# A change to a kernel

A Trainium2 kernel in Tile. Each change is traced through the code before it is run; then its result is given, and at the end why.

## The inputs

From the reference program:

~~~python
kernel_name = 'mk_gnn_resnorm_d1_gnn_r8_2b60a8'
~~~

The reference program's inputs, by name, type and shape:

~~~text
x: float32 [1250, 512]
src: int32 [40000]
dst: int32 [40000]
edge_attr_3: float32 [40000, 3]
edge_weight: float32 [40000]
L0_gnn_W1: float32 [128, 128]
L0_gnn_b1: float32 [128]
L0_gnn_W2: float32 [20, 384]
L0_gnn_b2: float32 [384]
L0_gnn_W3: float32 [128, 384]
L0_gnn_b3: float32 [384]
L0_gnn_U: float32 [128, 128]
L0_gnn_V: float32 [128, 128]
L0_gnn_Wu1: float32 [256, 128]
L0_gnn_bu1: float32 [128]
L0_gnn_Wu2: float32 [128, 384]
L0_gnn_bu2: float32 [384]
~~~

## The kernel

This version passes the check below. Parts that the changes do not touch are left out, as marked.

~~~python
import math
from contextlib import ExitStack
import numpy as np
import concourse.bass as bass
import concourse.tile as tile
from concourse import mybir
from concourse._compat import with_exitstack
F32 = mybir.dt.float32
F16 = mybir.dt.float16
BF16 = mybir.dt.bfloat16
F32R = mybir.dt.float32r
I32 = mybir.dt.int32
AF = mybir.ActivationFunctionType
ALU = mybir.AluOpType
AX = mybir.AxisListType
PSUM = bass.MemoryType.PSUM
P = 128
C = 128
V = 3 * C
R_CUT = 1.4415
N_RBF = 20
EPS = 1e-05
MAGIC = 12582912.0
TWO_PI = float(np.nextafter(np.float32(2.0 * math.pi), np.float32(0.0)))
NORM = 0.5 * math.sqrt(2.0 / R_CUT)
FEAT = 32
BIAS_ROWS = 33
CHUNK = 512
# ... lines 29 to 35 stand in the diff
REACH = GSPAN - SHARE + WIN
# ... lines 37 to 42 stand in the diff
LAG = 2
def by_component(ap):
    return ap.rearrange("p (k c) -> p k c", k=3)
class Shared:
    pass
@with_exitstack
def gnn_resnorm(
    ctx: ExitStack,
    tc: tile.TileContext,
    x: bass.AP,
    src: bass.AP,
    dst: bass.AP,
    edge_attr: bass.AP,
    edge_weight: bass.AP,
    w1: bass.AP,
    b1: bass.AP,
    w2: bass.AP,
    b2: bass.AP,
    w3: bass.AP,
    b3: bass.AP,
    u: bass.AP,
    v: bass.AP,
    wu1: bass.AP,
    bu1: bass.AP,
# ... lines 67 to 69 left out
):
# ... lines 71 to 73 left out
    NB = -(-n_nodes // P)
    tail = n_nodes - (NB - 1) * P
    NCH = -(-n_edges // CHUNK)
    NGR = -(-NCH // CPG)
    NCP = NGR * CPG
    sh = Shared()
    sh.x, sh.src, sh.dst, sh.edge_attr, sh.edge_weight, sh.out = (
        x, src, dst, edge_attr, edge_weight, out,
    )
    sh.n_nodes, sh.width, sh.n_edges, sh.NB, sh.tail = n_nodes, width, n_edges, NB, tail
    sh.NCH, sh.NGR, sh.NCP = NCH, NGR, NCP
    const = ctx.enter_context(tc.tile_pool(name="const", bufs=1))
    fields = ctx.enter_context(tc.tile_pool(name="fields", bufs=1))
# ... lines 87 to 100 left out
    sh.load_edges, sh.unfilled = load_edges, full // 32 * 32
    def numbers(shape, pattern, base, step, name):
        t = const.tile(shape, F32, name=name)
        nc.gpsimd.iota(
            t, pattern=pattern, base=base, channel_multiplier=step,
# ... lines 106 to 108 left out
    inside = SHARE * (NCP - 1) - MARGIN
    assert all(0 <= inside - (SHARE * c - MARGIN) < WIN for c in range(full, NCP))
# ... lines 111 to 113 left out
    sh.store = const.tile([P, NB * width * 3 // 2], F32, name="store")
    sh.xt = sh.store[:, : NB * width].rearrange("p (b f) -> p b f", f=width)
    last = n_nodes + MARGIN - (NB - 1) * P
    warm = const.tile([P, 1], F32, name="warm")
    nc.vector.memset(warm, 0.0)
    nc.vector.memset(sh.xt[last // 32 * 32 :, NB - 1, :], 0.0)
# ... lines 120 to 129 left out
    part = numbers([P, 1], [[0, 1]], 0, 1, "part")
# ... lines 131 to 138 left out
    sh.w1_sb, sh.w3_sb, sh.b3_sb = room[:C, :C], room[:C, C : C + V], room[0:1, C + V : C + 2 * V]
    sh.h_t = room[:C, C + 2 * V : C + 2 * V + NB * P]
    nc.sync.dma_start(sh.w1_sb, w1)
    sh.b1_sb = load(nc.sync, b1.rearrange("(p o) -> p o", o=1), [C, 1], "b1_sb")
# ... lines 143 to 145 left out
    for row in (0, BIAS_ROWS - 1):
        to = bias_f[row : row + 1, :]
        nc.sync.dma_start(to[:, :V], b3.rearrange("(o f) -> o f", o=1))
        nc.sync.dma_start(
            to[:, V:].rearrange("o (h c) -> o h c", c=C),
# ... lines 151 to 159 left out
    sh.w2_sb = w2_sb
    sh.u_sb = load(nc.gpsimd, u, [C, C], "u_sb")
    sh.v_sb = load(nc.gpsimd, v, [C, C], "v_sb")
    sh.wu1_sb = load(nc.gpsimd, wu1.rearrange("(h p) f -> p h f", p=C), [C, 2, C], "wu1_sb")
    sh.bu1_sb = load(nc.gpsimd, bu1.rearrange("(p o) -> p o", o=1), [C, 1], "bu1_sb")
    sh.wu2_sb = load(
        nc.gpsimd, wu2.rearrange("p (h c) -> p h c", c=C)[:, first_last, :], [C, 2, C], "wu2_sb"
    )
    sh.b3, sh.bu2 = b3, bu2
# ... lines 169 to 171 left out
    nc.vector.tensor_scalar(
        share, part[:NCP, :], float(SHARE), float(-MARGIN), op0=ALU.mult, op1=ALU.add
# ... lines 174 to 176 left out
    sh.ones_r = const.tile([BIAS_ROWS, P], F32R, name="ones_r")
    nc.vector.tensor_copy(sh.ones_r, ones[:BIAS_ROWS, :])
    nc.vector.tensor_scalar(half_n, half_n, 0.5, None, op0=ALU.mult)
    sh.ones, sh.ident, sh.lane, sh.part, sh.half_n = ones, ident, lane, part, half_n
    row_i = front.tile([P, 1], I32)
    nc.vector.tensor_copy(row_i, part)
    nc.vector.tensor_scalar(row_i, row_i, -WIN, None, op0=ALU.bitwise_and)
    place = front.tile([P, 3], F32)
    nc.vector.tensor_copy(place[:, 2:3], row_i)
    nc.vector.scalar_tensor_tensor(
        place[:, 0:1], place[:, 2:3], float(SHARE - WIN) / WIN, part, op0=ALU.mult, op1=ALU.add
    )
    nc.vector.tensor_scalar(
        place[:, 2:3], place[:, 0:1], float(P - GSPAN), float(-P), op0=ALU.is_ge, op1=ALU.mult
    )
    nc.vector.scalar_tensor_tensor(
        place[:, 1:2], place[:, 0:1], float(GSPAN), place[:, 2:3], op0=ALU.add, op1=ALU.add
    )
    sh.sel = const.tile([P, 2, P], F32, name="sel")
# ... lines 196 to 198 left out
    nc.vector.tensor_scalar(local_r, dst_r, share, None, op0=ALU.subtract)
# ... lines 200 to 203 left out
    nc.vector.tensor_scalar(ends[:, 1:2], ends[:, 1:2], float(WIN - 1), None, op0=ALU.is_gt)
# ... lines 205 to 211 left out
    sh.local = fields.tile([P, NGR, TPC * CPG], F32, name="local")
    sh.weight = fields.tile([P, NGR, TPC * CPG], F32, name="weight")
    sh.attr = fields.tile([P, NGR, TPC * CPG, 3], F32, name="attr")
    sh.src_i = fields.tile([P, NGR, TPC * CPG], I32, name="src_i")
    sh.src_f = fields.tile([P, NGR, TPC * CPG], F32, name="src_f")
    def by_tile(ps, t, col, per, to):
# ... lines 218 to 221 left out
        nc.scalar.copy(
            to.rearrange("p g (i j) -> p i g j", i=TPC),
            tp[:, :, :NCP].rearrange("p i (g j) -> p i g j", j=CPG),
# ... lines 225 to 233 left out
    def inner_layer(s_t, b0, n):
        hp = ps_front.tile([C, 4 * P], F32, name="hp", bufs=2)
        nc.tensor.matmul(hp[:, : n * P], sh.w1_sb, s_t[:, : n * P], start=True, stop=True)
        nc.scalar.activation(
            sh.h_t[:, b0 * P : (b0 + n) * P], hp[:, : n * P], AF.Silu, bias=sh.b1_sb
        )
    sh.by_tile = by_tile
    by_tile(ps_front, local_r, 0, 1, sh.local)
# ... lines 242 to 246 left out
    for s_t, span in zip(s_ts[1:], spans[1:]):
        inner_layer(s_t, *span)
    sh.bias = const.tile([BIAS_ROWS, V + 2 * C], F32R, name="bias")
    nc.vector.tensor_copy(sh.bias, bias_f)
    low_row = slice(BIAS_ROWS - 1, BIAS_ROWS)
    nc.vector.tensor_sub(sh.bias[low_row, :], bias_f[low_row, :], sh.bias[low_row, :])
    sh.table1 = tc.dram_tile([NB * P, V + 2 * C], F32, name="table1")
    sh.table2 = tc.dram_tile([NB * P, width], F32, name="table2")
# ... lines 255 to 260 left out
def places(sh, b):
    low = MARGIN if b == 0 else 0
    return low, min(P, sh.n_nodes + MARGIN - b * P), b * P - MARGIN + low
def by_sixteen(n):
    whole = n // 16 * 16
    return [(first, end) for first, end in ((0, whole), (whole, n)) if end > first]
def load_nodes(engine, sh, to, first, end, cols, at=0):
    low, high, node = places(sh, first)
    if end > first + 1:
        n = P * (end - first)
        engine.dma_start(
            to[:, first - at : end - at, cols],
# ... lines 273 to 275 left out
    for i, j in by_sixteen(high - low):
        engine.dma_start(to[low + i : low + j, first - at, cols], sh.x[node + i : node + j, cols])
def turns(nc, rbf, r, half_n, n):
    ratio = rbf.tile([P, n], F32, name="ratio")
    nc.vector.tensor_scalar(ratio, r, 1.0 / R_CUT, 1.0, op0=ALU.mult, op1=ALU.min)
    turn = rbf.tile([P, n, N_RBF + 1], F32, name="turn")
    nc.vector.tensor_mul(
        turn[:, :, :N_RBF],
        ratio[:, :, None].to_broadcast([P, n, N_RBF]),
        half_n[:, None, :].to_broadcast([P, n, N_RBF]),
    )
    nc.vector.tensor_scalar(turn[:, :, N_RBF], ratio, 0.5, 0.25, op0=ALU.mult, op1=ALU.add)
    whole = rbf.tile([P, n, N_RBF + 1], F32, name="whole")
    nc.vector.tensor_scalar(whole, turn, MAGIC, MAGIC, op0=ALU.add, op1=ALU.subtract)
    nc.vector.tensor_sub(turn, turn, whole)
    return turn
def waves(nc, rbf, turn, n):
    wave = rbf.tile([P, n, N_RBF + 1], F32, name="wave")
    nc.scalar.activation(wave, turn, AF.Sin, scale=TWO_PI)
    return wave
def damp(nc, rbf, r, wave, basis, n):
    inv = rbf.tile([P, n], F32, name="inv")
    nc.vector.reciprocal(inv, r)
    nc.vector.scalar_tensor_tensor(inv, r, R_CUT, inv, op0=ALU.is_lt, op1=ALU.mult)
    cut = rbf.tile([P, n], F32, name="cut")
    nc.vector.tensor_scalar(cut, wave[:, :, N_RBF], NORM, NORM, op0=ALU.mult, op1=ALU.add)
    nc.vector.tensor_mul(cut, cut, inv)
    nc.vector.tensor_mul(
        basis[:, :, :N_RBF],
        wave[:, :, :N_RBF],
        cut[:, :, None].to_broadcast([P, n, N_RBF]),
    )
def second_table(tc, sh):
    nc = tc.nc
    NB, width, x1, ident = sh.NB, sh.width, sh.x1, sh.ident
    with tc.tile_pool(name="upd1", bufs=1) as one, tc.tile_pool(
        name="upd2", bufs=2
    ) as two, tc.tile_pool(name="ps_upd", bufs=1, space=PSUM) as ps_upd:
        vu = one.tile([P, NB, V], F32)
        vv = one.tile([P, NB, V], F32)
        s_t = one.tile([C, NB, P], F32)
        length = one.tile([P, NB, C], F32)
        for b in range(NB):
# ... lines 319 to 323 left out
            nc.scalar.copy(s_t[:, b, :], tp[:, 3, :])
# ... lines 325 to 332 left out
            nc.scalar.copy(vu[:, b, :], vu_p.rearrange("p i c -> p (i c)"))
# ... lines 334 to 339 left out
            nc.scalar.copy(vv[:, b, :], vv_flat)
            square = two.tile([P, V], F32)
            nc.scalar.activation(square, vv_flat, AF.Square)
            nc.vector.tensor_reduce(
                length[:, b, :], square.rearrange("p (c k) -> p c k", k=3), AX.X, ALU.add
            )
        nc.scalar.activation(length, length, AF.Sqrt)
        for b in range(NB):
# ... lines 348 to 355 left out
            nc.scalar.activation(h_t, hp, AF.Silu, bias=sh.bu1_sb)
# ... lines 357 to 364 left out
            nc.vector.tensor_mul(
                row[:, :V].rearrange("p (c k) -> p c k", k=3),
                vu[:, b, :].rearrange("p (c k) -> p c k", k=3),
                s13[:, 0, :, None].to_broadcast([P, C, 3]),
# ... lines 369 to 372 left out
            nc.vector.tensor_reduce(
                dot, prod.rearrange("p (c k) -> p c k", k=3), AX.X, ALU.add
# ... lines 375 to 377 left out
def normalize(tc, sh, pool, row, y, low, high, node):
# ... lines 379 to 383 left out
    scale = pool.tile([P, 1], F32, name="scale")
    nc.vector.tensor_scalar(scale, moments[:, 1:2], EPS, None, op0=ALU.add)
    nc.scalar.activation(scale, scale, AF.Sqrt)
    nc.vector.reciprocal(scale, scale)
    nc.vector.tensor_scalar(
        y, row, moments[:, 0:1], scale, op0=ALU.subtract, op1=ALU.mult
    )
    for i, j in by_sixteen(high - low):
        nc.sync.dma_start(sh.out[node + i : node + j, :], y[low + i : low + j, :])
def first_table(tc, sh):
    nc = tc.nc
    NB = sh.NB
    with tc.tile_pool(name="node1", bufs=1) as one, tc.tile_pool(
        name="node2", bufs=2
    ) as two, tc.tile_pool(name="ps_node", bufs=2, space=PSUM) as ps_node:
        s_t = one.tile([C, NB * P], F32)
        h_t = one.tile([C, NB * P], F32)
        for b0 in range(0, NB, 4):
# ... lines 402 to 409 left out
            nc.scalar.activation(h_t[:, cols], hp[:, : n * P], AF.Silu, bias=sh.b1_sb)
# ... lines 411 to 415 left out
def table_row(nc, sh, pp, b, row):
    nc.scalar.copy(row[:, V:], pp[:, C:])
    nc.vector.tensor_mul(
        row[:, :V].rearrange("p (k c) -> p k c", k=3),
        sh.xt[:, b, :V].rearrange("p (c k) -> p k c", k=3),
        pp[:, None, :C].to_broadcast([P, 3, C]),
    )
    nc.sync.dma_start(sh.table1[b * P : (b + 1) * P, :], row)
def windowed(tc, sh):
    nc = tc.nc
    NB, NGR, NCH, width = sh.NB, sh.NGR, sh.NCH, sh.width
# ... lines 427 to 429 left out
    BANK = 512
    EPG = TPC * CPG
    ROWS = 4
    assert NP == PARTS * LOW and P == 2 * GSPAN and WIN == 2 * SHARE and NGR == 2 * NB
    assert LOW == 2 * P and PARTS * REACH <= BANK and sh.n_nodes + MARGIN <= NP
    def lanes(g, i, j):
        c = g * CPG + j
        if c >= NCH:
            return 0
        n = CHUNK if c < NCH - 1 else last_rows
        return max(0, min(P, n - i * P))
    batches = [(g, i) for g in range(NGR) for i in range(TPC) if lanes(g, i, 0)]
    NT = len(batches)
    def tiles(g, i):
        return [j for j in range(CPG) if lanes(g, i, j)]
    def runs(g, i):
        out = []
        for j in tiles(g, i):
            if out and lanes(g, i, out[-1][-1]) == lanes(g, i, j):
# ... lines 449 to 451 left out
        return [(slice(js[0], js[-1] + 1), len(js), lanes(g, i, js[0])) for js in out]
    def group_rows(g):
        return max(j + 1 for j in range(CPG) if lanes(g, 0, j)) * WIN
    def last_tile(g, j):
        return max(i for i in range(TPC) if lanes(g, i, j))
    resid = tc.dram_tile([NP, width], F32, name="resid")
    counts_scope = ExitStack()
    keep = counts_scope.enter_context(tc.tile_pool(name="keep", bufs=1))
    counts = keep.tile([P, NB, NGR * GSPAN + REACH - GSPAN], F16, name="counts")
    by_group = counts.rearrange("s (p h) n -> s h p n", h=2)
    def table2(b, k):
        if k < 2:
            return sh.xt[:, b, k * width // 2 : (k + 1) * width // 2].bitcast(BF16)
        at = NB * width + b * width // 2
        return sh.store[:, at : at + width // 2].bitcast(BF16)
    with tc.tile_pool(name="msg", bufs=4) as pool, tc.tile_pool(
        name="rbf", bufs=1
    ) as rbf, tc.manual_schedule(), ExitStack() as banks:
        number = pool.tile([P, LOW], F16, name="number", bufs=1)
        nc.gpsimd.iota(
            number, pattern=[[1, LOW]], base=0, channel_multiplier=0,
            allow_small_or_imprecise_dtypes=True,
        )
        turn = pool.tile([P, 2, N_RBF, EPG], F32, name="turn", bufs=1)
        NE = NGR * EPG
        every = sh.weight.rearrange("p g t -> p (g t)")
        inv = pool.tile([P, V], F32, name="vv", bufs=1)[:, :NE]
        ratio = pool.tile([P, NE], F32, name="ratio", bufs=1)
        quarter = pool.tile([P, 1], F32, name="quarter", bufs=1)
# ... lines 481 to 486 stand in the diff
            nc.vector.tensor_scalar(ratio, every, 1.0 / R_CUT, 1.0, op0=ALU.mult, op1=ALU.min)
            nc.vector.memset(quarter, 0.25 * TWO_PI)
            nc.scalar.activation(fade, ratio, AF.Sin, bias=quarter, scale=-0.5 * TWO_PI)
        def fades(part):
            if part == 0:
                nc.vector.reciprocal(inv, every)
                return
# ... lines 494 to 514 stand in the diff
            return ps_work.tile([P, BANK], F32, name="work")
        rows_of, msgs, onehots, turned, hots, spread = {}, {}, {}, {}, {}, {}
        aggs, adjs, ebs, pairs = {}, {}, {}, {}
        def gather(t):
            g, i = batches[t]
            rows_t = pool.tile([P, CPG, V + 2 * C], F32, name="rows_t", bufs=ROWS)
            for j in tiles(g, i):
                n = lanes(g, i, j)
                nc.gpsimd.indirect_dma_start(
                    out=rows_t[:n, j, :],
                    out_offset=None,
                    in_=sh.table1,
                    in_offset=bass.IndirectOffsetOnAxis(
                        ap=sh.src_i[:n, g, i * CPG + j : i * CPG + j + 1], axis=0
                    ),
                )
            rows_of[t] = rows_t
        def make_turns(g, n, part):
            shape = [P, n, N_RBF, EPG]
            args = turn[:, :n].rearrange("p g n t -> p (g n t)")
            if part == 0:
                share = ratio[:, g * EPG : (g + n) * EPG].rearrange("p (g t) -> p g t", t=EPG)
                nc.vector.tensor_mul(
                    turn[:, :n], share[:, :, None, :].to_broadcast(shape),
                    sh.half_n[:, None, :, None].to_broadcast(shape),
                )
            elif part == 1:
                wholes[g] = rbf.tile([P, 2 * N_RBF * EPG], F32, name="whole")[:, : n * N_RBF * EPG]
                nc.vector.tensor_scalar(
                    wholes[g], args, MAGIC, MAGIC, op0=ALU.add, op1=ALU.subtract
                )
            else:
                nc.vector.tensor_sub(args, args, wholes.pop(g))
                nc.scalar.activation(args, args, AF.Sin, scale=TWO_PI)
        wholes = {}
        basis = pool.tile([P, EPG, FEAT], F32, name="basis", bufs=1)
        nc.gpsimd.memset(basis[:, :, N_RBF:], 0.0)
        nc.gpsimd.memset(basis[:, :, N_RBF], 1.0)
        def make_basis(g):
            nc.vector.tensor_mul(
                basis[:, :, :N_RBF],
                turn[:, (g + 1) % 2 if g else 0].rearrange("p n t -> p t n"),
                fade[:, g * EPG : (g + 1) * EPG, None].to_broadcast([P, EPG, N_RBF]),
            )
        def turn_basis(g):
            tp = work()
            for i in range(TPC):
                nc.tensor.transpose(
                    tp[:, i * P : (i + 1) * P],
                    basis[:, i * CPG : (i + 1) * CPG, :].rearrange("p t f -> p (t f)"), ident,
                )
            turned[g] = pool.tile([P, TPC, P], F32, name="basis_t", bufs=2)
            nc.scalar.copy(turned[g].rearrange("p i e -> p (i e)"), tp)
        def make_hot(g):
            hot = pool.tile([P, EPG, WIN], F32, name="hot", bufs=2)
            nc.vector.tensor_tensor(
                hot,
                lane[:, None, :WIN].to_broadcast([P, EPG, WIN]),
                sh.local[:, g, :, None].to_broadcast([P, EPG, WIN]),
                op=ALU.is_equal,
            )
            hots[g] = hot
        def make_spread(g, half):
            if half == 0:
                spread[g] = pool.tile([P, EPG, 3, WIN], F32, name="spread", bufs=2)
            n = EPG // 2
            at = slice(half * n, (half + 1) * n)
            nc.vector.tensor_mul(
                spread[g][:, at],
                hots[g][:, at, None, :].to_broadcast([P, n, 3, WIN]),
                sh.attr[:, g, at, :, None].to_broadcast([P, n, 3, WIN]),
# ... lines 586 to 597 stand in the diff
            eb = ps_work.tile([P, CPG, BANK], F32, name="eb")
            for j in tiles(g, i):
                rows = slice(j * FEAT, j * FEAT + N_RBF + 1)
                nc.tensor.matmul(
                    eb[:, j, :V], turned[g][rows, i, :], sh.w2_sb[rows, :],
                    start=True, stop=True,
                )
            ebs[t] = eb
        def messages(t):
            g, i = batches[t]
            eb, rows_t = ebs.pop(t), rows_of.pop(t)
            msg = pool.tile([P, CPG, V + 2 * C], F32, name="msg", bufs=2)
            for js, n, m in runs(g, i):
                nc.vector.tensor_mul(msg[:m, js, V:], rows_t[:m, js, V:], eb[:m, js, C:V])
                nc.vector.tensor_mul(
                    msg[:m, js, :V].rearrange("p t (k c) -> p t k c", k=3),
                    rows_t[:m, js, :V].rearrange("p t (k c) -> p t k c", k=3),
                    eb[:m, js, None, :C].to_broadcast([m, n, 3, C]),
                )
            msgs[t] = msg
        def make_pair(t):
            g, i = batches[t]
            pair = pool.tile([P, CPG, PARTS * WIN], F16, name="pair", bufs=2)
            for js, n, m in runs(g, i):
                e = g * EPG + i * CPG + js.start
                shape = [m, n, PARTS * WIN // 2, 2]
                nc.vector.tensor_tensor(
                    pair[:m, js, :].rearrange("p t (l h) -> p t l h", h=2),
                    number[:m, : PARTS * WIN].rearrange("p (l h) -> p l h", h=2)[
                        :, None
                    ].to_broadcast(shape),
                    column[:m, e : e + n, None, :].to_broadcast(shape),
                    op=ALU.is_equal,
                )
            pairs[t] = pair
        def add_messages(t):
            g, i = batches[t]
            if i == 0:
                aggs[g] = ps_sum.tile([P, width], F32, name="agg")
            agg, msg, js = aggs[g], msgs.pop(t), tiles(g, i)
            for j in js:
                m = lanes(g, i, j)
                nc.tensor.matmul(
                    agg[j * WIN : (j + 1) * WIN, :], hots[g][:m, i * CPG + j, :],
                    msg[:m, j, :width], start=(i == 0), stop=False, skip_group_check=True,
                )
            for c in range(3):
                for j in js:
                    m = lanes(g, i, j)
                    nc.tensor.matmul(
                        agg[j * WIN : (j + 1) * WIN, c * C : (c + 1) * C],
                        spread[g][:m, i * CPG + j, c, :], msg[:m, j, width:],
                        start=False, stop=(i == last_tile(g, j) and c == 2),
                        skip_group_check=True,
                    )
# ... lines 653 to 671 stand in the diff
                assert rows == P
                sums[g] = pool.tile([P, width], F32, name="sums_0", bufs=1)
                nc.scalar.copy(sums[g], agg)
            else:
                if g + 2 < NGR:
                    assert rows == P
                    sums[g + 2] = pool.tile([P, width], F32, name="sums_1", bufs=2)
                    nc.scalar.copy(sums[g + 2][P - WIN :, :], agg[P - WIN :, :])
                if rows < KEPT:
                    assert rows == P - WIN
# ... lines 682 to 697 stand in the diff
            blk = work()
            for k in range(2):
                nc.tensor.matmul(
                    blk, sh.sel[:, k, :], sums.pop(2 * b + k), start=(k == 0), stop=(k == 1)
                )
            blks[b] = blk
        def take_block(b):
            blk, xb = blks.pop(b), sh.xt[:, b, :]
            x1 = pool.tile([P, width], F32, name="x1", bufs=2)
            nc.vector.tensor_add(
                x1[:, :V].rearrange("p (c k) -> p k c", k=3),
                xb[:, :V].rearrange("p (c k) -> p k c", k=3),
                by_component(blk[:, :V]),
            )
            nc.vector.tensor_add(x1[:, V:], xb[:, V:], blk[:, V:])
            x1s[b] = x1
        def keep_rest(b):
            nc.sync.dma_start(resid[b * P : (b + 1) * P, :], x1s[b])
        upd = {}
        def turn_nodes(b):
            tp = work()
            for i in range(4):
                nc.tensor.transpose(
                    tp[:, i * P : (i + 1) * P], x1s[b][:, i * C : (i + 1) * C], ident
                )
            x_t = pool.tile([P, 4, P], F32, name="x_t", bufs=1)
            nc.scalar.copy(x_t.rearrange("p i n -> p (i n)"), tp)
            upd[b] = [x_t]
        def times_u(b):
            (x_t,) = upd[b]
            vu_p = work()
# ... lines 729 to 733 left out
            nc.scalar.copy(vu, vu_p[:, :V])
            upd[b].append(vu)
        def times_uv(b):
            x_t, vu = upd[b]
            vv_p = work()
# ... lines 739 to 745 left out
            nc.scalar.copy(vv, vv_p[:, :V])
# ... lines 747 to 752 left out
        def lengths(b):
            square = upd[b].pop()
            tp = work()
            over_parts(tp[:, :P], square, True)
            upd[b].append(tp)
        def root(b):
            tp = upd[b].pop()
# ... lines 760 to 762 left out
        def hidden(b):
            x_t, vu, vv, n_t = upd[b]
            hp = work()
# ... lines 766 to 768 left out
        def curve(b):
            vu, vv, hp = upd[b]
            h_t = pool.tile([C, P], F32, name="h_t", bufs=1)
            nc.scalar.activation(h_t, hp[:, :P], AF.Silu, bias=sh.bu1_sb)
            upd[b] = [vu, vv, h_t]
        def layer(out, h_t, h, stop):
            bias = sh.bias[:, V + h * C : V + (h + 1) * C]
            nc.tensor.matmul(out, sh.ones_r, bias, start=True, stop=False)
            nc.tensor.matmul(out, h_t, sh.wu2_sb[:, h, :], start=False, stop=stop)
        def factors(b):
            vu, vv, h_t = upd[b]
            sp = work()
            layer(sp[:, :C], h_t, 0, True)
            s1 = pool.tile([P, C], F32, name="s1", bufs=1)
            nc.scalar.copy(s1, sp[:, :C])
            upd[b].append(s1)
        def scale_row(b):
            vu, vv, h_t, s1 = upd[b]
            row = x1s[b][:, :V]
            nc.vector.tensor_mul(
                row.rearrange("p (c k) -> p c k", k=3),
                vu.rearrange("p (c k) -> p c k", k=3),
                s1[:, :, None].to_broadcast([P, C, 3]),
            )
            prod = pool.tile([P, V], F32, name="square", bufs=1)
            nc.vector.tensor_mul(prod, row, vv)
            upd[b] = [h_t, prod]
        def end_row(b):
            h_t, prod = upd.pop(b)
            sp = work()
            layer(sp[:, :C], h_t, 1, False)
            over_parts(sp[:, :C], prod, False)
            nc.scalar.copy(x1s[b][:, V:], sp[:, :C])
        def part_row(b, k):
            if k < 2:
                nc.scalar.copy(table2(b, k), x1s[b])
            else:
                nc.vector.tensor_sub(table2(b, 2), x1s.pop(b), table2(b, 1))
        def less_part(b):
            nc.vector.tensor_sub(x1s[b], x1s[b], table2(b, 0))
        accs, rest, kept, held = {}, {}, {}, {}
        ACCS = 1 + 2 + CPG
# ... lines 811 to 824 stand in the diff
        def rows_from(ap, first, n):
            return ap[first * P : (first + n) * P, :].rearrange("(n p) f -> p n f", p=P)
        def load_x(first):
            n = min(5, NB - first)
            to = five_rows("rows_t", ROWS)
            if first == 0:
                nc.gpsimd.memset(to[:MARGIN, 0, :], 0.0)
            cols = slice(0, width)
            for b in range(first, first + n):
                if b in (0, NB - 1):
                    load_nodes(nc.scalar, sh, to, b, b + 1, cols, first)
            inner = [b for b in range(first, first + n) if b not in (0, NB - 1)]
            load_nodes(nc.scalar, sh, to, inner[0], inner[-1] + 1, cols, first)
            for k in range(n):
                kept[first + k] = to[:, k, :]
        def load_rest(first):
            n = min(5, NB - first)
            to = five_rows("msg", 2)
            nc.scalar.dma_start(to[:, :n, :], rows_from(resid, first, n))
            for k in range(n):
                b = first + k
                rows = places(sh, b)[1]
                rest[b] = to[:, k, :]
                nc.gpsimd.tensor_add(rest[b][:rows], rest[b][:rows], kept.pop(b)[:rows])
                if b in partial:
                    nc.gpsimd.tensor_add(rest[b], rest[b], partial.pop(b))
        def products(acc, b, first, end, start, stop):
            for a in range(first, end):
                for k in range(3):
                    nc.tensor.matmul(
                        acc, counts[:, a, b * P : (b + 1) * P], table2(a, k),
                        start=(start and a == first and k == 0),
# ... lines 857 to 873 stand in the diff
            normalize(tc, sh, pool, row, row, *places(sh, b))
        last_step = {}
        for t, (g, _) in enumerate(batches):
            last_step[g] = t
        first, early, late, dve = {}, {}, {}, {}
        def at(when, step, fn, *args):
            when.setdefault(step, []).append((fn, args))
        def pair_turns(g, part, t):
            n = min(2, NGR - g)
            if n > 0:
                at(dve, t, make_turns, g, n, part)
        for k in range(3):
            pair_turns(1, k, 0)
        for g in range(NGR):
            at(early, last_step[g] + 1, close_group, g)
            at(dve, last_step[g] + 1, add_counts, g)
        for t, (g, i) in enumerate(batches):
            if t + 1 < NT:
                at(early, t, mark_sources, t + 1)
            if g + 1 < NGR:
                if g % 2:
                    if i == 0:
                        at(dve, t, make_hot, g + 1)
                        at(early, t, turn_basis, g + 1)
# ... lines 898 to 913 left out
        begin, begins, ends = 0, [], {}
        for b in range(NB):
            begin = max(last_step[2 * b + 1] + 1, begin + 8)
            at(late, begin, sum_block, b)
            at(dve, begin + 1, take_block, b)
            at(dve, begin + 2, keep_rest, b)
            at(early, begin + 2, turn_nodes, b)
            at(early, begin + 3, times_u, b)
            at(late, begin + 3, times_uv, b)
            at(late, begin + 4, lengths, b)
            at(first, begin + 5, root, b)
            at(early, begin + 5, hidden, b)
            at(first, begin + 6, curve, b)
            at(early, begin + 6, factors, b)
            at(dve, begin + 7, scale_row, b)
            at(first, begin + 8, end_row, b)
            begins.append(begin)
            ends[b] = end = begin + 8
            steps = (1, 4, 5, 6) if end < NT else (0, 0, 0, 0)
            for when, step, fn, *args in (
                (first, steps[0], part_row, b, 0), (dve, steps[1], less_part, b),
                (late, steps[2], part_row, b, 1), (dve, steps[3], part_row, b, 2),
            ):
                at(when if end < NT else dve, end + step, fn, *args)
# ... lines 938 to 950 stand in the diff
            at(dve, free + 1 if first_b + 5 < NB else ends[NB - 1] - 5, load_rest, first_b)
        old = NB - 1
        units = [(b, a) for a in range(old) for b in range(ACCS) if a >= begun.get(b, 0)]
        spare = [(when, step) for step in range(free, ends[NB - 1] + 1) for when in (first, early, late)]
        for n, (b, a) in enumerate(units):
            when, step = spare[n * len(spare) // len(units)]
            at(when, step, add_out, b, a, a + 1)
        def run(when, step):
            for fn, args in when.get(step, []):
                fn(*args)
        edges = pool.tile([P, CPG, V + 2 * C], F32, name="rows_t", bufs=ROWS)
        edges = edges.rearrange("p j f -> p (j f)")[: sh.NCP, :]
        att_r, src_r, wgt_r = (edges[:, a * CHUNK : (a + n) * CHUNK] for a, n in ((0, 3), (3, 1), (4, 1)))
        nc.vector.memset(edges[sh.unfilled :, : 4 * CHUNK], 0.0)
        nc.vector.memset(wgt_r[sh.unfilled :, :], 1.0)
        sh.load_edges(wgt_r, sh.edge_weight)
        sh.load_edges(src_r.bitcast(I32), sh.src)
        sh.load_edges(att_r, sh.edge_attr, 3)
        def turn_weights():
            sh.by_tile(ps_rows, wgt_r, 0, 1, sh.weight)
        def turn_sources():
            nc.vector.tensor_scalar(src_r, src_r.bitcast(I32), float(MARGIN), None, op0=ALU.add)
            sh.by_tile(ps_rows, src_r, 0, 1, sh.src_f)
            nc.vector.tensor_copy(sh.src_i, sh.src_f)
# ... lines 975 to 977 left out
        with tc.tile_pool(name="ps_rows", bufs=1, space=PSUM) as ps_rows:
# ... lines 979 to 984 left out
            for b in range(NB):
                if b % 4 == 0:
                    name, bufs = (("rows_t", ROWS), ("msg", 2), ("msg", 2))[b // 4]
                    row = pool.tile([P, CPG, V + 2 * C], F32, name=name, bufs=bufs)
                pp = ps_rows.tile([P, BANK], F32, name="pp", bufs=4)[:, :V]
                nc.tensor.matmul(pp, sh.ones_r, sh.bias[:, :V], start=True, stop=False)
# ... lines 991 to 994 left out
                for fn in beside.get(b, ()):
# ... lines 996 to 999 left out
            split_sources(0)
            split_sources(1)
# ... lines 1002 to 1006 left out
            nc.scalar.copy(ut, ut_p)
            uv_p = ps_rows.tile([C, C], F32, name="uv_p")
            nc.tensor.matmul(uv_p, ut, sh.v_sb, start=True, stop=True)
            nc.scalar.copy(uv_sb, uv_p)
        ps_work = banks.enter_context(tc.tile_pool(name="ps_work", bufs=1, space=PSUM))
        ps_sum = banks.enter_context(tc.tile_pool(name="ps_sum", bufs=1, space=PSUM))
        turn_basis(0)
        mark_sources(0)
        ahead = 2
        for t in range(min(ahead, NT)):
            gather(t)
        edge_factors(0)
        for t in range(max(*early, *late, *dve) + 1):
            if t + ahead < NT:
                gather(t + ahead)
            if t < NT:
                messages(t)
            if t < NT:
                make_pair(t)
            run(first, t)
            if 1 <= t <= NT:
                add_messages(t - 1)
                count_links(t - 1)
            run(early, t)
            if t + 1 < NT:
                edge_factors(t + 1)
            run(late, t)
            run(dve, t)
        for b in range(ACCS):
            add_out(b, old, NB)
        assert NB == ACCS + 3
        add_out(ACCS + 1, begun.get(ACCS + 1, 0), NB)
# ... lines 1039 to 1047 stand in the diff
    with ExitStack() as ctx:
        _general(ctx, tc, sh)
def _general(ctx, tc, sh):
    nc = tc.nc
    n_edges, width, NB = sh.n_edges, sh.width, sh.NB
    lane, ident = sh.lane, sh.ident
    nc.vector.memset(sh.xt[:, NB - 1, :], 0.0)
    nc.scalar.dma_start(
        sh.xt[:, : NB - 1, :], sh.x[: (NB - 1) * P, :].rearrange("(b p) f -> p b f", p=P)
    )
    nc.scalar.dma_start(sh.xt[: sh.tail, NB - 1, :], sh.x[(NB - 1) * P :, :])
    nc.sync.dma_start(sh.b3_sb, sh.b3.rearrange("(o f) -> o f", o=1))
    first_table(tc, sh)
    EP = max(p for p in range(1, P + 1) if n_edges % p == 0)
    EJ = n_edges // EP
    NG = n_edges // (GROUP * P) + NB
    NT = NG * GROUP
    edges = ctx.enter_context(tc.tile_pool(name="edges", bufs=1))
    sh.bu2_sb = edges.tile([P, 2, C], F32, name="bu2_sb")
    for h, first in ((0, 0), (1, 2 * C)):
        part_of = bass.AP(tensor=sh.bu2.tensor, offset=sh.bu2.offset + first, ap=[[0, P], [1, C]])
        nc.sync.dma_start(sh.bu2_sb[:, h, :], part_of)
    x1 = sh.x1 = sh.xt
    xt = edges.tile([P, NB, width], F32)
# ... lines 1072 to 1086 left out
    before = edges.tile([P, P], F32)
    diff = sort_pool.tile([P, P], I32)
    nc.gpsimd.iota(diff, pattern=[[1, P]], base=0, channel_multiplier=-1)
    nc.vector.tensor_scalar(before, diff, 0.0, None, op0=ALU.is_gt)
# ... lines 1091 to 1102 left out
    slots = edges.tile([P, NT, REC], F32)
    nc.gpsimd.memset(slots, 0.0)
    nc.gpsimd.memset(slots[:, :, 3], 1.0)
    nc.gpsimd.memset(slots[:, :, 4], -1.0)
    nc.sync.dma_start(records.rearrange("(p t) f -> p t f", t=NT), slots)
# ... lines 1108 to 1119 left out
    for b in range(NB):
        nc.vector.tensor_scalar(mine[:, b, :], blk_i, float(b), None, op0=ALU.is_equal)
        nc.vector.tensor_tensor_scan(
            upto[:, b, :], ones[:EP, :EJ], mine[:, b, :], 0.0, op0=ALU.mult, op1=ALU.add
# ... lines 1124 to 1127 left out
    end = edges.tile([P, NB], F32)
    first = sort_pool.tile([EP, NB], F32)
    with tc.tile_pool(name="ps_sort", bufs=1, space=PSUM) as ps_sort:
# ... lines 1131 to 1135 left out
        nc.vector.tensor_scalar(groups_i, count, float(GROUP * P - 1), None, op0=ALU.add)
# ... lines 1137 to 1141 left out
        nc.vector.tensor_tensor_scan(end, ones[:, :NB], groups, 0.0, op0=ALU.mult, op1=ALU.add)
        nc.vector.tensor_sub(start, end, groups)
        nc.vector.tensor_scalar(
            first, start[:EP, :], float(GROUP * P), -1.0, op0=ALU.mult, op1=ALU.add
        )
        nc.vector.tensor_add(first, first, rows_before)
    for b in range(NB):
        nc.vector.scalar_tensor_tensor(
            upto[:, b, :], upto[:, b, :], first[:, b : b + 1], mine[:, b, :],
            op0=ALU.add, op1=ALU.mult,
        )
    slot = sort_pool.tile([EP, EJ], F32)
    nc.vector.tensor_reduce(slot, upto.rearrange("p b j -> p j b"), AX.X, ALU.add)
# ... lines 1155 to 1161 left out
    nc.vector.scalar_tensor_tensor(row_i, lane_i, float(NT), tile_i, op0=ALU.mult, op1=ALU.add)
    scatters = []
    for j in range(EJ):
# ... lines 1165 to 1170 left out
        tc.declare_no_dep(st.ins, group="scatters", reason="each edge has a slot of its own")
# ... lines 1172 to 1175 left out
    for b in range(1, NB):
        nc.vector.scalar_tensor_tensor(
            keep, group_no, start[:, b : b + 1], keep, op0=ALU.not_equal, op1=ALU.mult
        )
    last_f = edges.tile([P, NB], F32)
    nc.vector.tensor_scalar(last_f, end, -1.0, float(P), op0=ALU.add, op1=ALU.mult)
    last_i = edges.tile([P, NB], I32)
    nc.vector.tensor_scalar(last_i, last_f, sh.part, None, op0=ALU.add)
    sort_scope.close()
    got = nc.sync.dma_start(slots, records.rearrange("(p t) f -> p t f", t=NT))
# ... lines 1186 to 1189 left out
    nc.vector.tensor_copy(src_i, slots[:, :, 5])
# ... lines 1191 to 1195 left out
    with tc.tile_pool(name="rbf", bufs=2) as rbf:
        for q in range(NQ):
            ts = slice(q * TQ, (q + 1) * TQ)
            wave = waves(nc, rbf, turns(nc, rbf, slots[:, ts, 3], sh.half_n, TQ), TQ)
            damp(nc, rbf, slots[:, ts, 3], wave, basis[:, ts, :], TQ)
    def edge_sums(table, sums, begin, finish, add, pool, ps_agg):
# ... lines 1202 to 1204 left out
        def close_group(g):
            total_g = pool.tile([P, width], F32, name="total_g", bufs=4)
            nc.vector.scalar_tensor_tensor(
                total_g, running[0], keep[:, g : g + 1], aggs.pop(g), op0=ALU.mult, op1=ALU.add
# ... lines 1209 to 1211 left out
        for step in range(NT + LAG):
            t = step
            if t < NT:
# ... lines 1215 to 1223 left out
                nc.vector.tensor_scalar(hots[t], lane, slots[:, t, 4:5], None, op0=ALU.is_equal)
            t = step - LAG
            if t >= 0:
# ... lines 1227 to 1229 left out
                nc.tensor.matmul(
                    aggs[g], hots.pop(t), finish(t), start=(i == 0), stop=(i == GROUP - 1)
# ... lines 1232 to 1235 left out
        for b in range(NB):
# ... lines 1237 to 1243 left out
            add(b, block)
    with tc.tile_pool(name="msg", bufs=4) as pool, tc.tile_pool(
        name="ps_agg", bufs=2, space=PSUM
    ) as ps_agg, tc.tile_pool(name="ps_eb", bufs=4, space=PSUM) as ps_eb, tc.tile_pool(
        name="ps_bt", bufs=2, space=PSUM
    ) as ps_bt, tc.manual_schedule():
        basis_t, ebs, msgs = {}, {}, {}
        def turn_basis(g):
# ... lines 1252 to 1256 left out
            nc.scalar.copy(basis_t[g], tp)
        def edge_factors(t):
# ... lines 1259 to 1261 left out
            ebs[t] = ps_eb.tile([P, V], F32, name="eb")
# ... lines 1263 to 1266 left out
        def begin1(t, rows_t):
            if t + LEAD < NT:
                edge_factors(t + LEAD)
            eb = ebs.pop(t)
            msg = pool.tile([P, V + 2 * C], F32, name="msg")
            nc.vector.tensor_mul(msg[:, V:], rows_t[:, V:], eb[:, C:])
            along = pool.tile([P, V], F32, name="along")
            for k in range(3):
                nc.scalar.activation(
                    along[:, k * C : (k + 1) * C], msg[:, V + C :], AF.Copy,
                    scale=slots[:, t, k : k + 1],
                )
            nc.vector.tensor_mul(
                by_component(msg[:, :V]),
                by_component(rows_t[:, :V]),
                eb[:, None, :C].to_broadcast([P, 3, C]),
            )
            msgs[t] = msg, along
        def finish1(t):
            msg, along = msgs.pop(t)
# ... lines 1287 to 1300 left out
    with tc.tile_pool(name="fin", bufs=3) as pool, tc.tile_pool(
        name="ps_fin", bufs=2, space=PSUM
    ) as ps_agg:
# ... lines 1304 to 1310 left out
        with tc.manual_schedule():
            edge_sums(sh.table2, sums2, rows_of.__setitem__, rows_of.pop, add2, pool, ps_agg)
# ... lines 1313 to 1341 left out
~~~

## The check

Each version is built for the chip and then run in the instruction-level simulator with its race detector on. The run must end, and the outputs must be finite and agree with the reference within bounds. A version can fail by a data race, a semaphore race, a deadlock, NaN or inf, wrong values, a read of memory that it has not written, or a refusal by the build. The simulator fills memory that was never written with NaN and refuses most reads of bytes that still belong to an earlier tile. Tile gives a tile its slot at its first write; tiles of one tag take their slots in the order in which the code first writes them, while other ready work may be reordered; a deadlock over slots is found when the kernel is built.

## Change 1, to the kernel above

~~~diff
--- before.py
+++ after.py
@@ -29,7 +29,6 @@
 TPC = CHUNK // P
 CPG = 4
 SHARE = 16
-MOST = 6
 MARGIN = 8
 WIN = SHARE + 2 * MARGIN
 GSPAN = CPG * SHARE
@@ -37,6 +36,7 @@
 KEPT = P - 2 * MARGIN
 LOW = 256
 PARTS = 5
+PACK = 4096.0
 REC = 8
 GROUP = 4
 LEAD = 3
@@ -481,6 +481,8 @@
         fade = pool.tile([P, NE], F32, name="fade", bufs=1)
         src_f = sh.src_f.rearrange("p g t -> p (g t)")
         low = pool.tile([P, NE], F32, name="low", bufs=1)
+        worth, less = every, src_f
+        magic = pool.tile([P, 2], F32, name="magic", bufs=1)
         column = pool.tile([P, NE, 2], F16, name="column", bufs=1)
         part = pool.tile([P, V], F32, name="square", bufs=1)[:, :NE]
         def ratios():
@@ -494,21 +496,31 @@
             nc.vector.scalar_tensor_tensor(inv, every, R_CUT, inv, op0=ALU.is_lt, op1=ALU.mult)
             nc.vector.tensor_scalar(fade, fade, NORM, NORM, op0=ALU.mult, op1=ALU.add)
             nc.vector.tensor_mul(fade, fade, inv)
-        def split_sources(half):
-            if half == 0:
-                nc.vector.tensor_scalar(
-                    part, src_f, 1.0 / LOW, -0.5 + 0.5 / LOW, op0=ALU.mult, op1=ALU.add
-                )
-                nc.vector.tensor_scalar(part, part, MAGIC, MAGIC, op0=ALU.add, op1=ALU.subtract)
+        def floors(to, size):
+            nc.vector.tensor_scalar(
+                to, src_f, 1.0 / size, -0.5 + 0.5 / size, op0=ALU.mult, op1=ALU.add
+            )
+            nc.vector.tensor_scalar(to, to, MAGIC, MAGIC, op0=ALU.add, op1=ALU.subtract)
+        def split_sources(step):
+            if step == 0:
+                floors(part, LOW)
                 nc.vector.scalar_tensor_tensor(
-                    low, part, float(LOW), src_f, op0=ALU.mult, op1=ALU.subtract
+                    column, part[:, :, None].to_broadcast([P, NE, 2]), float(WIN),
+                    sh.local.rearrange("p g t -> p (g t)")[:, :, None].to_broadcast([P, NE, 2]),
+                    op0=ALU.mult, op1=ALU.add,
                 )
                 return
+            floors(worth, P)
             nc.vector.scalar_tensor_tensor(
-                column, part[:, :, None].to_broadcast([P, NE, 2]), float(WIN),
-                sh.local.rearrange("p g t -> p (g t)")[:, :, None].to_broadcast([P, NE, 2]),
-                op0=ALU.mult, op1=ALU.add,
-            )
+                low, worth, float(P), src_f, op0=ALU.mult, op1=ALU.subtract
+            )
+            nc.vector.scalar_tensor_tensor(
+                worth, part, -2.0, worth, op0=ALU.mult, op1=ALU.add
+            )
+            nc.vector.tensor_scalar(worth, worth, PACK - 1.0, 1.0, op0=ALU.mult, op1=ALU.add)
+            nc.vector.tensor_scalar(less, worth, -1.0, None, op0=ALU.mult)
+            for k in range(2):
+                nc.vector.memset(magic[:, k : k + 1], (MAGIC, -MAGIC)[k])
         sums = {1: pool.tile([P, width], F32, name="sums_1", bufs=2)}
         nc.gpsimd.memset(sums[1][P - WIN :, :], 0.0)
         def work():
@@ -586,12 +598,16 @@
             )
         def mark_sources(t):
             g, i = batches[t]
-            one = pool.tile([P, CPG, LOW], F16, name="one", bufs=3)
+            one = pool.tile([P, CPG, P], F16, name="one", bufs=3)
             for j in tiles(g, i):
                 e = g * EPG + i * CPG + j
-                nc.scalar.activation(one[:, j, :], number, AF.Abs, bias=low[:, e : e + 1])
-            marks = one[:, : len(tiles(g, i)), :].rearrange("p t f -> p (t f)")
-            nc.scalar.activation(marks, marks, AF.Relu, scale=-1.0, bias=1.0)
+                nc.scalar.activation(one[:, j, :], number[:, :P], AF.Abs, bias=low[:, e : e + 1])
+            for j in tiles(g, i):
+                e = g * EPG + i * CPG + j
+                nc.scalar.activation(
+                    one[:, j, :], one[:, j, :], AF.Relu,
+                    scale=less[:, e : e + 1], bias=worth[:, e : e + 1],
+                )
             onehots[t] = one
         def edge_factors(t):
             g, i = batches[t]
@@ -653,19 +669,18 @@
         def count_links(t):
             g, i = batches[t]
             if i == 0:
-                adjs[g] = ps_sum.tile([P, 2, BANK], F32, name="adj")
+                adjs[g] = ps_sum.tile([P, BANK], F32, name="adj")
             adj, one, pair, js = adjs[g], onehots.pop(t), pairs.pop(t), tiles(g, i)
-            for h in range(2):
-                to = adj[:, h, : PARTS * REACH].rearrange("s (p n) -> s p n", n=REACH)
-                for j in js:
-                    m = lanes(g, i, j)
-                    at = j * SHARE
-                    nc.tensor.matmul(
-                        to[:, :, at : at + WIN], one[:m, j, h * P : (h + 1) * P],
-                        pair[:m, j, :].rearrange("e (p n) -> e p n", n=WIN),
-                        start=(i == 0 and j == js[0]), stop=(i == last_tile(g, j)),
-                        skip_group_check=True,
-                    )
+            to = adj[:, : PARTS * REACH].rearrange("s (p n) -> s p n", n=REACH)
+            for j in js:
+                m = lanes(g, i, j)
+                at = j * SHARE
+                nc.tensor.matmul(
+                    to[:, :, at : at + WIN], one[:m, j, :],
+                    pair[:m, j, :].rearrange("e (p n) -> e p n", n=WIN),
+                    start=(i == 0 and j == js[0]), stop=(i == last_tile(g, j)),
+                    skip_group_check=True,
+                )
         def close_group(g):
             agg, rows = aggs.pop(g), group_rows(g)
             if g % 2 == 0:
@@ -682,16 +697,26 @@
                     nc.vector.memset(sums[g][rows:KEPT, :], 0.0)
                 rows = min(rows, KEPT)
                 nc.scalar.copy(sums[g][:rows, :], agg[:rows, :])
-            adj = adjs[g][:, :, : PARTS * REACH].rearrange("s h (p n) -> s h p n", n=REACH)
+            adj = adjs[g][:, : PARTS * REACH]
+            high = pool.tile([P, PARTS * REACH], F32, name="high", bufs=1)
+            nc.scalar.activation(high, adj, AF.Identity, scale=1.0 / PACK, bias=magic[:, 0:1])
+            both = pool.tile([P, 2, PARTS * REACH], F16, name="both", bufs=1)
+            nc.scalar.activation(both[:, 1, :], high, AF.Identity, bias=magic[:, 1:2])
+            boths[g] = both
+        def add_counts(g):
+            adj, both = adjs.pop(g)[:, : PARTS * REACH], boths.pop(g)
+            nc.vector.scalar_tensor_tensor(
+                both[:, 0, :], both[:, 1, :], -PACK, adj, op0=ALU.mult, op1=ALU.add
+            )
+            both = both.rearrange("s h (p n) -> s h p n", n=REACH)
             new, reach = REACH - GSPAN if g else 0, tiles(g, 0)[-1] * SHARE + WIN
-            nc.scalar.copy(
-                by_group[:, :, :, g * GSPAN + new : g * GSPAN + reach], adj[:, :, :, new:reach]
-            )
-        def add_counts(g):
-            adj = adjs.pop(g)[:, :, : PARTS * REACH].rearrange("s h (p n) -> s h p n", n=REACH)
+            nc.vector.tensor_copy(
+                by_group[:, :, :, g * GSPAN + new : g * GSPAN + reach], both[:, :, :, new:reach]
+            )
             if g:
                 to = by_group[:, :, :, g * GSPAN : (g + 1) * GSPAN - (2 * GSPAN - REACH)]
-                nc.vector.tensor_add(to, to, adj[:, :, :, : REACH - GSPAN])
+                nc.vector.tensor_add(to, to, both[:, :, :, : REACH - GSPAN])
+        boths = {}
         x1s = {}
         blks = {}
         def sum_block(b):
@@ -811,14 +836,15 @@
         def accumulator(b):
             if b == ACCS + 1:
                 return work()
-            n = b % ACCS
-            if n == 0:
+            if b in (0, ACCS):
                 return ps_sum.tile([P, width], F32, name="agg")
-            name, banks, k = ("adj", 2, n - 1) if n < 3 else ("eb", CPG, n - 3)
-            if k == 0 or b > ACCS:
-                of = ps_sum if name == "adj" else ps_work
-                held[name] = of.tile([P, banks, BANK], F32, name=name)
-            return held[name][:, k, :]
+            if b in (1, ACCS + 2):
+                return ps_sum.tile([P, BANK], F32, name="adj")
+            if b == 2:
+                return ps_sum.tile([P, BANK], F32, name="begun")
+            if b == 3:
+                held["eb"] = ps_work.tile([P, CPG, BANK], F32, name="eb")
+            return held["eb"][:, b - 3, :]
         def five_rows(name, bufs):
             to = pool.tile([P, CPG, V + 2 * C], F32, name=name, bufs=bufs)
             return to.rearrange("p h f -> p (h f)").rearrange("p (n f) -> p n f", f=width)
@@ -857,17 +883,18 @@
                         stop=(stop and a == end - 1 and k == 2),
                     )
         begun, partial = {}, {}
-        def begin_out(b, first, end):
-            if first == 0:
-                accs[b] = work()
-            products(accs[b], b, first, end, first == 0, end == begun[b])
-            if end == begun[b]:
+        def begin_out(b, a, last, kept):
+            if a == 0:
+                accs[b] = ps_sum.tile([P, BANK], F32, name="begun")
+            products(accs[b], b, a, a + 1, a == 0, last and not kept)
+            if last and not kept:
                 partial[b] = pool.tile([P, width], F32, name=f"begun_{b}", bufs=1)
                 nc.scalar.copy(partial[b], accs.pop(b))
         def add_out(b, first, end):
-            if first == begun.get(b, 0):
+            new = b not in accs
+            if new:
                 accs[b] = accumulator(b)
-            products(accs[b], b, first, end, first == begun.get(b, 0), end == NB)
+            products(accs[b], b, first, end, new, end == NB)
         def end_out(b):
             row = rest.pop(b)
             nc.vector.tensor_add(row, row, accs.pop(b))
@@ -938,13 +965,11 @@
         for g in range(3, NGR, 2):
             pair_turns(g, 1, last_step[g - 2])
             pair_turns(g, 2, last_step[g - 2] + 1)
-        for c in range(4, NB):
-            b, n, t = c - 2, min(c - 1, MOST), begins[c - 1] + 6
-            begun[b] = n
-            slots = ((late, t), (early, t + 1), (late, t + 1))
-            for k in range(n):
-                when, step = slots[k * len(slots) // n]
-                at(when, step, begin_out, b, k, k + 1)
+        for c, b in zip(range(3, NB), (0, 1, 3, 4, 5, 6, 2)):
+            n = begun[b] = c - 1
+            for a in range(n):
+                t = begins[c - 1] + (a * (CPG + 3) // (n - 1))
+                at(early, t, begin_out, b, a, a == n - 1, c == NB - 1)
         free = last_step[NGR - 1] + 2
         for first_b in range(0, NB, 5):
             at(dve, free, load_x, first_b)
@@ -1039,9 +1064,8 @@
         end_out(0)
         add_out(ACCS, begun.get(ACCS, 0), NB)
         end_out(1)
-        end_out(2)
         add_out(ACCS + 2, begun.get(ACCS + 2, 0), NB)
-        for b in (*range(3, ACCS), ACCS + 1, ACCS, ACCS + 2):
+        for b in (*range(2, ACCS), ACCS + 1, ACCS, ACCS + 2):
             end_out(b)
     counts_scope.close()
 def general(tc, sh):
~~~

### Trace

1. The hunks, in order.
- Constants: `MOST` goes, `PACK = 4096.0` comes.
- Setup: `worth` and `less` become names for `every` (sh.weight) and `src_f`. A `magic` [P, 2] tile is added.
- `floors` and `split_sources`: `column` moves to step 0, and `low`, `worth`, `less` and `magic` are filled in step 1.
- `mark_sources`: `one` shrinks to [P, CPG, P] F16, with a Relu per tile that uses pointer scale and bias.
- `count_links`: `adj` goes from two banks to one, with one matmul per tile.
- `close_group` and `add_counts`: new `high` and `both` tiles unpack the counts.
- `accumulator`, `begin_out`, `add_out`: new PSUM tag `begun`, and a changed map of accumulators.
- Schedule of `begin_out`: b in (0,1,3,4,5,6,2).
- Tail: `end_out(2)` moves later.

2. Sizes. `LOW == 2 * P` = 256 and PARTS = 5, so NP = 1280. `by_group` splits NB as (p h), so NB = 10, NGR = 20 and ACCS = 7, and `NB == ACCS + 3` holds. WIN = 32, GSPAN = 64, REACH = 80, and PARTS*REACH = 400 fp32 = 1600 bytes, inside one bank.

3. Does the floor hold at its edges? For src = 128k: k - 0.5 + 1/256 rounds to k. For 128k+127: k + 0.496 rounds to k. So `low` = -(src mod 128). `worth - 2*part` is 0 or 1, and times 4095 plus 1 it gives 1 or 4096. Both are exact in F16.

4. Who still reads sh.weight and src_f when they are overwritten? `src_i` is copied from `src_f` inside `turn_sources`. `ratios` and `fades` read `every`. Their calls lie in left-out lines, while the two `split_sources` calls stand after the loop that runs `beside`. No printed reader comes later. `column` is built from `part` before `worth` changes.

5. Marks: Abs gives |s - src mod 128|, at most 127. Relu(-worth*d + worth) gives worth at d = 0 and 0 at d >= 1. The operands `less` and `worth` are [P, 1] fp32 in SBUF, legal on ScalarE. `pair` still reads `number[:m, :160]`, within 256.

6. Decoding: adj = lo + 4096*hi. The first activation makes adj/4096 + MAGIC, which rounds to hi while lo < 2048. The second subtracts MAGIC exactly. Then -4096*hi + adj = lo, with one PSUM input and one SBUF input, legal on VectorE. `magic` is written by memsets in `split_sources(1)`, before any `close_group`. The numbers are right for columns that were written.

7. Are all 400 columns of `adj` written? For g = 0, tiles j = 0..3 write n = 0..31, 16..47, 32..63 and 48..79 of each part, so all 80 are covered. Group 9 is the same. The last group, g = 19, remains. `close_group` carries `if rows < KEPT: assert rows == P - WIN`, that is rows = 96 and three tiles. With WIN = 32 this says `lanes(19, 0, 3)` is 0. All the other asserts fix this one shape, and that branch serves only a short final group. The line that sets the edge count is left out; NCH = 79 is inferred here from the assert, and the 40000 entries of `src` in the input list give the same.

8. With three tiles the matmuls of group 19 write at = 0, 16 and 32, so n = 0..63. Columns 64..79 of each of the five parts are written by nobody in this tile. The before version read only `adj[:, :, :, new:reach]` with reach = 2*16 + 32 = 64, and in `add_counts` columns 0..15. The new version reads `adj = adjs[g][:, : PARTS * REACH]` whole in the `high` activation, and whole again in `scalar_tensor_tensor`. `start=True` on j = 0 clears written bits over the bank but not the data, as "PSUM — Partial Sum Buffer" in the Trainium skill states. So those 80 columns keep group 18's values, bytes of the earlier `adj` tile of a one-buffer tag. The later `new:reach` cut drops these values, so the output would be unharmed, but the read itself is one that the check refuses.

9. PSUM room: work 1, eb 4, agg 1, adj 1, begun 1 make 8 banks. SBUF: `one` saves 3072 bytes over three buffers, `high` and `both` add 3200, and `magic` is small. Six `begun_b` partials stand before (b = 2..7) and after. Growth is small.

10. Do the `begun` tiles overlap? begins[b] = 8b + 8, since last_step[2b+1] = 8b + 7. For c = 3, b = 0: a = 0 at 24, a = 1 at 31, with a copy out at 31. c = 4 starts at 32. c = 9 starts at 72 after c = 8 ends at 71. Each release precedes the next first write.

11. Are the tables ready? The last a = c-2 runs at 8c + 7, and its table ends at dve step 8c + 6. For c = 3, a = 1 at 31 comes after 30. For c = 9, a = 7 at 79 comes after 78. Counts for b = 3 come from group 7, added at step 32, before its begin at 40.

12. Spare units: 28 over 33 slots, from step 78 to 88. The first a = 8 unit is n = 21, slot 24, step 86, after table 8 is finished at 80. Accumulator 2 is already in `accs`, so `new` is false and start stays false. b = 3 is met before 4, 5 and 6, so `held["eb"]` exists. `agg` and `adj` of group 19 are done at step 77, before 78.

13. Tail: block 7 takes `agg` after `end_out(0)`, block 9 takes `adj` after `end_out(1)`, and block 8 takes work. Block 2 is ended later on its own bank. No cycle appears, and each partial is made before its `load_rest`.

14. Weighing: arithmetic, schedule and banks close. What stays open is step 8, the full-width read of `adj` in a three-tile last group. It is independent of schedule and is met at `close_group(19)`. It rests on the inferred short group. Forecast: the simulator refuses that read of bytes still belonging to the previous `adj` tile.

Verdict before the run: it reads memory that it has not written, or goes out of bounds (chance of passing: 23 in 100).

### Result

The version read memory that it had not written, or went out of bounds.

~~~text
RuntimeError: Attempt to read data for psum tensor adj_5564 (id: 239) accessed memory that's potentially conflicting with
  - adj_5319 (line 672, id: 228)
~~~

## Trying a fix

Step 8 found this. `adj_5564` is the reading tile, likely group 19's with its inferred three tiles; `adj_5319` is the earlier tile in the one-buffer slot, likely group 18's. Both full-width reads, in `close_group` and `add_counts`, must stop at `reach` in each part.

~~~diff
--- before.py
+++ after.py
@@ -698,17 +698,19 @@
                 rows = min(rows, KEPT)
                 nc.scalar.copy(sums[g][:rows, :], agg[:rows, :])
-            adj = adjs[g][:, : PARTS * REACH]
-            high = pool.tile([P, PARTS * REACH], F32, name="high", bufs=1)
+            reach = tiles(g, 0)[-1] * SHARE + WIN
+            adj = adjs[g][:, : PARTS * REACH].rearrange("s (p n) -> s p n", n=REACH)[:, :, :reach]
+            high = pool.tile([P, PARTS, REACH], F32, name="high", bufs=1)[:, :, :reach]
             nc.scalar.activation(high, adj, AF.Identity, scale=1.0 / PACK, bias=magic[:, 0:1])
-            both = pool.tile([P, 2, PARTS * REACH], F16, name="both", bufs=1)
-            nc.scalar.activation(both[:, 1, :], high, AF.Identity, bias=magic[:, 1:2])
+            both = pool.tile([P, 2, PARTS, REACH], F16, name="both", bufs=1)
+            nc.scalar.activation(both[:, 1, :, :reach], high, AF.Identity, bias=magic[:, 1:2])
             boths[g] = both
         def add_counts(g):
+            new, reach = REACH - GSPAN if g else 0, tiles(g, 0)[-1] * SHARE + WIN
             adj, both = adjs.pop(g)[:, : PARTS * REACH], boths.pop(g)
+            adj = adj.rearrange("s (p n) -> s p n", n=REACH)[:, :, :reach]
             nc.vector.scalar_tensor_tensor(
-                both[:, 0, :], both[:, 1, :], -PACK, adj, op0=ALU.mult, op1=ALU.add
-            )
-            both = both.rearrange("s h (p n) -> s h p n", n=REACH)
-            new, reach = REACH - GSPAN if g else 0, tiles(g, 0)[-1] * SHARE + WIN
+                both[:, 0, :, :reach], both[:, 1, :, :reach], -PACK, adj,
+                op0=ALU.mult, op1=ALU.add,
+            )
             nc.vector.tensor_copy(
                 by_group[:, :, :, g * GSPAN + new : g * GSPAN + reach], both[:, :, :, new:reach]
~~~

With three tiles, both reads of `adj` now cover columns 0..63 of each part, which the matmuls of i = 0 write; full groups still cover 80. Later reads of `both` end at `reach` or at 16, so they stay within written bytes. Tile sizes do not change. The new risk is small, a strided view on each engine. The larger one is a fault in the accumulator tail, or a left-out reader of `sh.weight`, that the first stop hid. Chance of passing: 85 in 100.

The patched version passed the check.

The run confirms that reads ending at `reach` pass, and that the later accumulator tail hid no second fault; the patched version was not run on a chip. This cures the fault: the stale columns are no longer read. The one-bank `adj` and the packed decoding stay, and nothing is given up. The narrowed `high` and `both` were not tested alone. The patch changes nothing for a group with four tiles, so some group has fewer. By `NGR = -(-NCH // CPG)` only the last group can be short, and `assert rows == P - WIN` gives it three tiles. With step 2's NGR = 20, the reader is group 19.

## Why change 1 failed

The deciding rule is the stated check: the simulator refuses most reads of bytes that still belong to an earlier tile, these reads of `adj` included, even when the values are thrown away later. Before the change the slice stood inside the PSUM reads, as `adj[:, :, :, new:reach]` and `adj[:, :, :, : REACH - GSPAN]`.

On a chip (not run) the code settles that the stale columns are decoded element by element and then dropped by `both[:, :, :, new:reach]` and the 16-column add. Only the checker objects.

The trace in hindsight. The cause forecast was the real one. Steps 7 and 8 decided it.

Step 12 is false in its numbers: "33 slots, from step 78 to 88". With NCH = 79 chunk 76 is full, so group 19 has four batches, `last_step` is 79, `free` is 81, and there are 24 slots from 81 to 88. "slot 24, step 86" should be slot 18, step 87; "done at step 77" should be 80, and "before 78" should be before 81. Its conclusion survives.

NCH = 79 was inferred from an assert; the failed run and the patched run together bear it out. The calls of `ratios` and `fades` in step 4 also lie in left-out lines; the patched version keeps the same aliases and passes, which bears step 4 out.

To carry over. When a change moves a slice from a PSUM read to after the decoding, recount the columns the matmuls write in the group that writes the fewest, here the short last one, and compare them with the full width now read.
